# A change to a kernel

A Trainium2 kernel in raw Bass. Each change is traced through the code before it is run; then its result is given, and at the end why.

## The inputs

From the reference program:

~~~python
kernel_name = 'mk_cond_resid_d4_seqx_r8_8d15ba'
~~~

The reference program's inputs, by name, type and shape:

~~~text
x: float32 [128, 32, 128]
cond_1024: float32 [128, 128]
L0_cond_W_f: float32 [128, 128]
L0_cond_b_f: float32 [128]
L0_cond_W_i: float32 [128, 128]
L0_cond_b_i: float32 [128]
L0_cond_W_h: float32 [128, 128]
L0_cond_b_h: float32 [128]
L1_cond_W_router: float32 [8, 256]
L1_cond_router_bias: float32 [8]
L1_cond_s_w1: float32 [2, 256, 128]
L1_cond_s_w3: float32 [2, 256, 128]
L1_cond_s_w2: float32 [2, 128, 256]
L1_cond_r_w1: float32 [8, 128, 128]
L1_cond_r_w2: float32 [8, 128, 128]
L2_cond_weight: float32 [128, 128]
L3_cond_base_layer: float32 [128, 128]
L3_cond_w1: float32 [128, 128]
L3_cond_b1: float32 [128]
L3_cond_w2: float32 [128, 2048]
L3_cond_b2: float32 [2048]
L3_cond_ln_g: float32 [128]
L3_cond_ln_b: float32 [128]
~~~

## The kernel

This version passes the check below. Parts that the changes do not touch are left out, as marked.

~~~python
from contextlib import ExitStack
import concourse.bass as bass
from concourse import mybir
F32 = mybir.dt.float32
F32R = mybir.dt.float32r
BF16 = mybir.dt.bfloat16
ALU = mybir.AluOpType
ACT = mybir.ActivationFunctionType
AX_X = mybir.AxisListType.X
P = 128
B, S = 128, 32
N = B * S
NE, NS = 8, 4
RANK = 8
EPS = 1e-8
LN_EPS = 1e-5
GATE_EPS = 1e-9
BIG = 1e30
BANK = 512
TILES = ((0, 512), (512, 1024), (1536, 1024), (2560, 1024), (3584, 512))
NT = len(TILES)
T = 1024
TB = T // S
PAD = S + 1
NK = NS + NE
LAG = 3
NTT = N // P
GP = B // 16
V_BF, V_BI, V_BH, V_LNG, V_LNB, V_B1, V_B2 = 0, 1, 2, 3, 4, 5, 6
V_COLS = V_B2 + 2 * RANK
AHEAD = 3
UP, SIDE, XUP, XDOWN, DOWN = 0, NS, 2 * NS, 2 * NS + NE, 2 * NS + 2 * NE
SPLIT_BLOCKS = 2 * NS + NE
SPLITS = ((), (5, 6, 7, 8, 9, 10), (4, 5, 6, 7, 8, 9, 10),
          (2, 3, 4, 5, 6, 7, 8, 9, 10), (4, 5, 6, 7, 8, 9, 10))
SPLIT_LIST = [(t, k) for t in range(len(TILES)) for k in SPLITS[t]]
W1C = (3 * NS + 2 * NE) * P
WARM = 7
WARM_AE, WARM_H, WARM_XA = 5, 3, 5
LATE = 3
GATES_AT = (3, 2, 2, 2, 2)
MOD_AT, RANK_AT, LAST_AT = (4, 4, 4, 4, 4), (6, 6, 6, 6, 7), (8, 8, 8, 8, 9)
SIGMOID_AT = (9, 9, 9, 9, 9)
INITIAL_AT, SCALING_AT, ADD_AT, WEIGH_AT, HIDDEN_AT = (
    (3, 1, 1, 1, 1), (4, 2, 2, 2, 2), (5, 3, 3, 3, 3), (5, 4, 4, 4, 4), (6, 6, 6, 6, 6))
ROUND_X0_AT, SPLIT_X0_AT = (6, 6, 6, 6, 6), (8, 8, 8, 8, 8)
ROUND_X1_AT, SPLIT_X1_AT = (8, 8, 8, 8, 8), (9, 9, 9, 9, 9)
XBT_AT = 8
C1_AT = 1
USES = ["f0", "i0", "c0", "f1", "i1", "ae", "xb", "logits0"]
for _t in range(NT):
    for _k in range(NK):
        if _k == GATES_AT[_t]:
            USES.append(f"gates{_t}")
        if _t > 0 or _k >= NS:
            USES.append(f"z{_t}.{_k}")
        if _k < NS:
            USES.append(f"g{_t}.{_k}")
        if _t == 0 and _k == C1_AT:
# ... lines 60 to 71 left out
PAIRS = 3
PLACE = {name: (i % PAIRS, i // PAIRS) for i, name in enumerate(USES)}
UP_BANK, SIDE_BANK = slice(0, BANK), slice(BANK, 2 * BANK)
def build(nc, xT, w0, w1, w2, w3, cond, condT, wr, vec, rbias, outT, gates_dram):
    with ExitStack() as ctx:
        def sb(name, shape, dt=F32):
            return ctx.enter_context(nc.sbuf_tensor(name, shape, dt))
        def sem(name):
            return ctx.enter_context(nc.semaphore(name))
        X = sb("X", [P, N])
        xs_hi = [sb(f"xs_hi{i}", [P, T], F32R) for i in range(2)]
        xs_lo = [sb(f"xs_lo{i}", [P, T], F32R) for i in range(2)]
        w1_hi = sb("w1_hi", [P, SPLIT_BLOCKS * P], F32R)
        w1_lo = sb("w1_lo", [P, SPLIT_BLOCKS * P], F32R)
# ... lines 86 to 106 left out
        w3_sb = sb("w3_sb", [P, P + 2 * P * RANK])
        XA = sb("XA", [P, T])
        XBT = sb("XBT", [P, T])
# ... lines 110 to 119 left out
        BT = P // S
# ... lines 121 to 128 left out
        hT = sb("hT", [P, B])
# ... lines 130 to 138 left out
        w1_raw = post[:, 0:SPLIT_BLOCKS * P]
        XB = X[:, TILES[LATE][0]:TILES[LATE][0] + T]
        gate_rows = [g_rows[:, e, :] for e in range(5)] + [w3_sb[:, P + i * T:P + (i + 1) * T] for i in range(2)]
        ROWS = len(gate_rows)
# ... lines 143 to 156 left out
            def steps(self, padded):
                return padded.rearrange("p (b s) -> p b s", s=PAD)[:, :, 1:PAD]
# ... lines 159 to 170 left out
        pair = [ctx.enter_context(nc.psum_tensor(f"pair{i}", [P, T], F32)) for i in range(PAIRS)]
        acc = ctx.enter_context(nc.psum_tensor("acc", [P, T], F32))
# ... lines 173 to 178 left out
        blank_ready = sem("blank_ready")
        const_step, ident_ready, tile_mask = sem("const_step"), sem("ident_ready"), sem("tile_mask")
        scan_consts, own_ready, seeded = sem("scan_consts"), sem("own_ready"), sem("seeded")
        filled = [sem(f"pair_filled{i}") for i in range(PAIRS)]
        up_filled, up_drained = sem("up_filled"), sem("up_drained")
        drained = [sem(f"pair_drained{i}") for i in range(PAIRS)]
        fourth_ready, cl_full, cl_spread = sem("fourth_ready"), sem("cl_full"), sem("cl_spread")
        ln_stats, ln_var, ln_log, ln_rs, ln_out = (sem(f"ln{i}") for i in range(5))
        ae_scaled, h_full, h_biased, h_erf = (sem(n) for n in ("ae_scaled", "h_full", "h_biased", "h_erf"))
        xa_full, xa_read = sem("xa_full"), sem("xa_read")
        mod_in, d_full, d_log, d_ready, w2_ready = (
            sem("mod_in"), sem("d_full"), sem("d_log"), sem("d_ready"), sem("w2_ready"))
        gate_sum, log_sum, recip_sum = sem("gate_sum"), sem("log_sum"), sem("recip_sum")
        f_normed, f_padded, info = sem("f_normed"), sem("f_padded"), sem("info")
        init_scan, x_initial, scaling = sem("init_scan"), sem("x_initial"), sem("scaling")
        weighed, hidden, x1_ready = sem("weighed"), sem("hidden"), sem("x1_ready")
        x1_hi, x1_lo = sem("x1_hi"), sem("x1_lo")
        w1_rounded, w1_split = sem("w1_rounded"), sem("w1_split")
        route_step, gates_made = sem("route_step"), sem("gates_made")
        gates_out, gated = sem("gates_out"), sem("gated")
        gates_in = [sem(f"gates_in{e}") for e in range(NE)]
        chunk_done = sem("chunk_done")
        hid_hi, hid_lo = sem("hid_hi"), sem("hid_lo")
        h_added = sem("h_added")
        x0_rounded, x0_split = sem("x0_rounded"), sem("x0_split")
        w0_rounded, w0_split, wd_rounded, wd_split = (
            sem("w0_rounded"), sem("w0_split"), sem("wd_rounded"), sem("wd_split"))
# ... lines 206 to 210 left out
        END = NT - 1
        END_N = TILES[END][1]
        END_PIECES = [(h, slice(h * END_N // 2, (h + 1) * END_N // 2)) for h in range(2)]
        def at(h):
            return slice(h * BANK, h * BANK + END_N // 2)
        def tile(buf, t):
            c0, n = TILES[t]
            return buf[:, c0:c0 + n]
        def by_batch(ap):
            return ap.rearrange("p (b s) -> p b s", s=S)
        def per_batch(tab, c0, n):
            return tab[:, c0 // S:(c0 + n) // S].unsqueeze(2).to_broadcast([P, n // S, S])
        def w1_of(i):
            return w1_hi[:, i * P:(i + 1) * P], w1_lo[:, i * P:(i + 1) * P]
        def w1_third(i):
            return slice(i * NE * P, (i + 1) * NE * P)
        def wait_filled(eng, name):
            s, n = PLACE[name]
            eng.wait_ge(filled[s], n + 1)
            return pair[s], drained[s]
        def wait_drained(eng, name):
            s, n = PLACE[name]
            eng.wait_ge(drained[s], n + 1)
        def take_pair(pe, name):
            s, n = PLACE[name]
            if n > 0:
                pe.wait_ge(drained[s], n)
            return pair[s], filled[s]
        def split_count(t, k):
            return SPLIT_LIST.index((t, k)) + 1
        def wait_x1(eng, t):
            if t < 2:
                eng.wait_ge(x1_ready, t + 1)
            else:
                eng.wait_ge(h_added, 16 * (t - 1))
        block = ctx.enter_context(nc.Block())
        @block.sync
        def _(sp):
            sp.dma_start(w0_sb[:, :], w0).then_inc(w0_in, 16)
            sp.dma_start(condT_sb[:, :], condT).then_inc(small_in, 16)
            sp.dma_start(wr_sb[:, :], wr).then_inc(small_in, 16)
            sp.dma_start(w2_sb[:, :], w2).then_inc(w2_in, 16)
            sp.dma_start(cond_sb[:, :], cond).then_inc(cond_in, 16)
            sp.dma_start(tile(X, 1), tile(xT, 1)).then_inc(x_in[1], 16)
            sp.dma_start(w3_sb[:, :], w3).then_inc(w3_in, 16)
            sp.dma_start(w1_raw[:, w1_third(0)], w1[:, w1_third(0)]).then_inc(w1_in[0], 16)
            sp.dma_start(wd_sb[:, :], w1[:, XDOWN * P:W1C]).then_inc(wd_in, 16)
            sp.dma_start(w1_raw[:, w1_third(1)], w1[:, w1_third(1)]).then_inc(w1_in[1], 16)
            for t in range(2, NT):
                if t != LATE:
                    sp.dma_start(tile(X, t), tile(xT, t)).then_inc(x_in[t], 16)
            for t in range(NT):
                c0, n = TILES[t]
                at = gates_dram[NE * c0:NE * (c0 + n)]
                wait_drained(sp, f"gates{t}")
                sp.dma_start(at.rearrange("(r c) -> r c", c=P), gates_T[0:routes[t].w, :]).then_inc(gates_out, 16)
                sp.wait_ge(gates_out, 16 * (t + 1))
                for e in range(NE):
                    row = t * NE + e
                    if e >= AHEAD:
                        sp.wait_ge(gated, row - AHEAD + 1)
                    elif t > 0:
                        sp.wait_ge(gated, t * NE)
                    if t == 0 and row == 5:
                        sp.wait_ge(xa_full, 1)
                    if t == 0 and row == 6:
                        wait_filled(sp, "xb")
                    sp.dma_start(gate_rows[row % ROWS][:, 0:n], at[e * n:(e + 1) * n].partition_broadcast(P)).then_inc(
                        gates_in[e], 16)
                if t == 0:
                    wait_filled(sp, "xbT")
                    sp.dma_start(tile(X, LATE), tile(xT, LATE)).then_inc(x_in[LATE], 16)
                if t > 0:
                    wait_drained(sp, f"last{t - 1}")
                    sp.dma_start(tile(outT, t - 1), tile(X, t - 1)).then_inc(y_out, 16)
            for h, c in END_PIECES:
                sp.wait_ge(end_y, h + 1)
                sp.dma_start(tile(outT, END)[:, c], tile(X, END)[:, c]).then_inc(y_out, 16)
            sp.wait_ge(y_out, 16 * (NT + 1))
        @block.gpsimd
        def _(pool):
            pool.dma_start(rb_sb[:, :], rbias.partition_broadcast(P)).then_inc(rbias_in, 16)
            nc.gpsimd.memset(eps_c[:, 0:1], EPS).then_inc(const_step, 1)
            nc.gpsimd.memset(eps_c[:, 1:2], LN_EPS).then_inc(const_step, 1)
            nc.gpsimd.memset(ident[:, :], 0.0).then_inc(const_step, 1)
            pool.wait_ge(const_step, 3)
            nc.gpsimd.affine_select(out=ident[:, :], in_=ident[:, :], compare_op=ALU.not_equal, fill=1.0,
                                    base=0, pattern=[[-1, P]], channel_multiplier=1).then_inc(ident_ready, 1)
            nc.gpsimd.memset(of_tile[:, :], 1.0).then_inc(tile_mask, 1)
            pool.wait_ge(tile_mask, 1)
            nc.gpsimd.affine_select(out=of_tile[:, :], in_=of_tile[:, :], compare_op=ALU.is_ge, fill=0.0,
                                    base=0, pattern=[[-BT, NTT]], channel_multiplier=1).then_inc(tile_mask, 1)
            pool.wait_ge(tile_mask, 2)
            nc.gpsimd.affine_select(out=of_tile[:, :], in_=of_tile[:, :], compare_op=ALU.is_ge, fill=0.0,
                                    base=BT - 1, pattern=[[BT, NTT]], channel_multiplier=-1).then_inc(tile_mask, 1)
            def seed(t):
                l, b0 = layer0[t], TILES[t][0] // S
                nc.gpsimd.tensor_copy(l.seeds.rearrange("p (b s) -> p b s", s=PAD)[:, :, 0:1],
                                      condT_sb[:, b0:b0 + l.nb].unsqueeze(2)).then_inc(seeded, 1)
# ... lines 310 to 312 left out
            nc.gpsimd.memset(mask_H[:, :], 1.0).then_inc(scan_consts, 1)
            pool.wait_ge(scan_consts, 4)
            pool.wait_ge(small_in, 16 * 2)
            seed(0)
            nc.gpsimd.memset(ones_R[:, :].rearrange("p (b s) -> p b s", s=PAD)[:, :, 0:1], 1.0).then_inc(scan_consts, 1)
# ... lines 318 to 320 left out
            for e in range(NE):
                nc.gpsimd.memset(rank_e[:, e:e + 1], float(NE - e)).then_inc(scan_consts, 1)
            pool.wait_ge(scan_consts, 8)
            seed(1)
            nc.gpsimd.memset(own[:, :, :], 1.0).then_inc(own_ready, 1)
            pool.wait_ge(own_ready, 1)
            nc.gpsimd.affine_select(out=own[:, :, :], in_=own[:, :, :], compare_op=ALU.is_ge, fill=0.0,
                                    base=0, pattern=[[-RANK, 16], [0, S]], channel_multiplier=1).then_inc(own_ready, 1)
            pool.wait_ge(own_ready, 2)
            nc.gpsimd.affine_select(out=own[:, :, :], in_=own[:, :, :], compare_op=ALU.is_ge, fill=0.0,
                                    base=RANK - 1, pattern=[[RANK, 16], [0, S]],
                                    channel_multiplier=-1).then_inc(own_ready, 1)
            def add_hidden(t):
                pool.wait_ge(x_initial, t + 1)
                pool.wait_ge(hidden, t + 1)
                pool.dma_start(tile(X, t), layer0[t].F, accum_op=ALU.add).then_inc(h_added, 16)
            pool.wait_ge(wd_rounded, 2)
            pool.dma_start(wd_lo[:, :], wd_sb[:, :], accum_op=ALU.add).then_inc(wd_split, 16)
            for t in range(1, NT):
                if t + 1 < NT:
                    pool.wait_ge(init_scan, t + 1)
                    seed(t + 1)
                    add_hidden(t + 1)
        @block.scalar
        def _(a):
            a.dma_start(tile(X, 0), tile(xT, 0)).then_inc(x_in[0], 16)
# ... lines 347 to 349 left out
            a.wait_ge(const_step, 2)
            def gates(t, between=None):
                l = layer0[t]
                if t >= 2:
                    wait_x1(a, t - 1)
                ps, read = wait_filled(a, f"f{t}")
                nc.scalar.activation(l.F, ps[:, 0:l.n], ACT.Sigmoid, bias=vec_sb[:, V_BF:V_BF + 1]).then_inc(read, 1)
                if between is not None:
                    between()
                ps, read = wait_filled(a, f"i{t}")
                nc.scalar.activation(l.G[:, 0:l.n], ps[:, 0:l.n], ACT.Sigmoid,
                                     bias=vec_sb[:, V_BI:V_BI + 1]).then_inc(read, 1)
            def reciprocal(t):
                l = layer0[t]
# ... lines 364 to 367 left out
            def add_eps(t):
                l = layer0[t]
                a.wait_ge(f_normed, t + 1)
                nc.scalar.activation(l.steps(l.fp), l.steps(l.fp), ACT.Identity,
                                     bias=eps_c[:, 0:1]).then_inc(f_padded, 1)
            def scores(t):
                ps, read = wait_filled(a, f"logits{t}")
                nc.scalar.activation(routes[t].flat_S, ps[:, 0:routes[t].w], ACT.Sigmoid).then_inc(read, 1)
            def store_gates(t):
                ps, read = wait_filled(a, f"gates{t}")
                if t > 0:
                    a.wait_ge(gates_out, 16 * t)
                nc.scalar.copy(gates_T[0:routes[t].w, :], ps[0:routes[t].w, 0:P]).then_inc(read, 1)
            def activate(t, k):
                n = TILES[t][1]
                if t == 0 and k < NS:
                    a.wait_ge(up_filled, k + 1)
                    ps = pair[PLACE[f"g0.{k}"][0]][:, UP_BANK]
                    nc.scalar.activation(act[:, k, 0:n], ps, ACT.Silu).then_inc(up_drained, 1)
                    return
                ps, read = wait_filled(a, f"z{t}.{k}")
                old = (t, k - 4) if k >= 4 else (t - 1, k + NK - 4)
                if old[0] >= 1 and old[1] in SPLITS[old[0]]:
                    a.wait_ge(hid_lo, split_count(*old))
                elif old[0] >= 0:
                    a.wait_ge(chunk_done, old[0] * NK + old[1] + 1)
                nc.scalar.activation(act[:, k % 4, 0:n], ps[:, 0:n], ACT.Silu if k < NS else ACT.Gelu).then_inc(read, 1)
            def round_hidden(t, k):
                n = TILES[t][1]
                if k < NS:
                    wait_drained(a, f"g{t}.{k}")
                else:
                    a.wait_ge(gated, t * NE + k - NS + 1)
                c = split_count(t, k)
                if c > LAG:
                    old = SPLIT_LIST[c - 1 - LAG]
                    a.wait_ge(chunk_done, old[0] * NK + old[1] + 1)
                i = (split_count(t, k) - 1) % LAG
                nc.scalar.copy(h_hi[:, i, 0:n], act[:, k % 4, 0:n]).then_inc(hid_hi, 1)
            def round_first_input(t):
                a.wait_ge(x_in[t], 16)
                if t > 2:
                    wait_filled(a, f"c{t - 1}")
                nc.scalar.copy(x0_hi[:, 0:TILES[t][1]], tile(X, t)).then_inc(x0_rounded, 1)
            def round_input(t):
                wait_x1(a, t)
                if t >= 3:
                    wait_filled(a, f"z{t - 2}.{NK - 1}")
                nc.scalar.copy(xs_hi[t % 2][:, 0:TILES[t][1]], tile(X, t)).then_inc(x1_hi, 1)
            def round_w1(i):
                a.wait_ge(w1_in[i], 16)
                nc.scalar.copy(w1_hi[:, w1_third(i)], w1_raw[:, w1_third(i)]).then_inc(w1_rounded, 1)
            def scale_cond():
                ps, _ = wait_filled(a, "ae")
                nc.scalar.activation(aeT[:, :], ps[:, 0:B], ACT.Identity, bias=vec_sb[:, V_LNB:V_LNB + 1],
                                     scale=vec_sb[:, V_LNG:V_LNG + 1]).then_inc(ae_scaled, 1)
            def hidden_erf():
                a.wait_ge(h_full, 1)
                ps = pair[PLACE["ae"][0]][:, BANK:BANK + B]
                nc.scalar.activation(h_z, ps, ACT.Identity, bias=vec_sb[:, V_B1:V_B1 + 1]).then_inc(h_biased, 1)
                a.wait_ge(h_biased, 1)
                nc.scalar.activation(h_e, h_z, ACT.Erf, scale=0.5 ** 0.5).then_inc(h_erf, 1)
            def generated(ps, dst, col):
                for r in range(RANK):
                    done = nc.scalar.activation(dst.rearrange("p (b r) -> p r b", r=RANK)[:, r, :],
                                                ps[:, r * B:(r + 1) * B], ACT.Identity, scale=0.5,
                                                bias=vec_sb[:, col + r:col + r + 1])
                return done
            def output(t):
                n = TILES[t][1]
                ps, read = wait_filled(a, f"last{t}")
                nc.scalar.copy(tile(X, t), ps[:, 0:n]).then_inc(read, 1)
            gates(0)
            a.preload_act_table_set("natural_log_exp_and_others")
# ... lines 442 to 444 left out
            a.wait_ge(d_full, 1)
            nc.scalar.activation(dT[:, :], d_ps, ACT.Ln, bias=eps_c[:, 0:1]).then_inc(d_log, 1)
            a.wait_ge(ln_log, 1)
            nc.scalar.activation(rs[:, 1:2], rs[:, 0:1], ACT.Exp, scale=-0.5).then_inc(ln_rs, 1)
            a.wait_ge(d_log, 1)
            nc.scalar.activation(dT[:, :], dT[:, :], ACT.Exp, scale=-0.5).then_inc(d_ready, 1)
            add_eps(0)
            a.preload_act_table_set("sigmoid_and_others")
            scale_cond()
            gates(1, hidden_erf)
            ps, read = wait_filled(a, "xb")
            generated(ps, XB, V_B2 + RANK).then_inc(read, 1)
            scores(0)
            nc.scalar.copy(w0_hi[:, :], w0_sb[:, :]).then_inc(w0_rounded, 1)
            for t in range(NT):
                if t + 1 < NT:
                    a.preload_act_table_set("natural_log_exp_and_others")
                    reciprocal(t + 1)
                a.preload_act_table_set("silu_and_others")
                for k in range(NS):
                    if k == GATES_AT[t]:
                        store_gates(t)
                    activate(t, k)
                    if t == 0 and k == 1:
                        a.wait_ge(xa_full, 1)
                        generated(acc, XA[:, :], V_B2).then_inc(xa_read, 1)
                    if k - 1 in SPLITS[t]:
                        round_hidden(t, k - 1)
                    if k == (2 if t == 0 else 1) and t + 1 < NT:
                        add_eps(t + 1)
                a.preload_act_table_set("gelu_and_others")
                for k in range(NS, NK):
                    activate(t, k)
                    if k - 1 in SPLITS[t]:
                        round_hidden(t, k - 1)
                    if k == ROUND_X0_AT[t] and t + 2 < NT:
                        round_first_input(t + 2)
                    if t == 0:
                        if k == XBT_AT:
                            ps, read = wait_filled(a, "xbT")
                            nc.scalar.copy(XBT[:, :], ps[:, :]).then_inc(read, 1)
                        if k in (7, 8):
                            round_w1(k - 7)
# ... lines 488 to 506 left out
        def _(v):
            nc.vector.memset(blank, 0.0).then_inc(blank_ready, 1)
            v.wait_ge(ident_ready, 1)
            nc.vector.tensor_reduce(fourth[:, :], ident[:, :].rearrange("p (t q) -> p q t", q=BT), AX_X,
                                    ALU.add).then_inc(fourth_ready, 1)
            v.wait_ge(fourth_ready, 1)
            nc.vector.tensor_copy(quarter[:, :, :],
# ... lines 514 to 532 left out
            def candidate(t):
                l = layer0[t]
                ps, read = wait_filled(v, f"c{t}")
                wait_drained(v, f"i{t}")
                nc.vector.scalar_tensor_tensor(out=l.C, in0=ps[:, 0:l.n], scalar=vec_sb[:, V_BH:V_BH + 1],
                                               in1=l.G[:, 0:l.n], op0=ALU.add, op1=ALU.mult).then_inc(read, 1)
            def normalise(t):
                normalise_forget(t)
                normalise_input(t)
            def normalise_forget(t):
                l = layer0[t]
                v.wait_ge(recip_sum, t + 1)
                nc.vector.tensor_tensor(l.steps(l.fp), by_batch(l.F), by_batch(l.Sum[:, 0:l.n]),
                                        ALU.mult).then_inc(f_normed, 1)
            def normalise_input(t):
                l = layer0[t]
                wait_drained(v, f"c{t}")
                nc.vector.tensor_tensor(l.C, l.C, l.Sum[:, 0:l.n], ALU.mult).then_inc(info, 1)
            def scan_initial(t):
                l = layer0[t]
                v.wait_ge(f_padded, t + 1)
                v.wait_ge(seeded, t + 1)
                v.wait_ge(info, t + 1)
                nc.vector.tensor_tensor_scan(l.Sum, l.fp, l.seeds, 0.0, ALU.mult, ALU.add).then_inc(init_scan, 1)
            def scan_scaling(t):
                l = layer0[t]
                nc.vector.tensor_tensor_scan(l.G[:, ::-1], l.fp[:, ::-1], l.ones[:, ::-1], 1.0, ALU.mult,
                                             ALU.add).then_inc(scaling, 1)
            def add_initial(t):
                l = layer0[t]
                v.wait_ge(init_scan, t + 1)
                nc.vector.tensor_tensor(by_batch(tile(X, t)), by_batch(tile(X, t)), l.steps(l.Sum),
                                        ALU.add).then_inc(x_initial, 1)
            def weigh(t):
                l = layer0[t]
                v.wait_ge(scaling, t + 1)
                nc.vector.tensor_tensor(by_batch(l.C), by_batch(l.C), l.steps(l.G), ALU.mult).then_inc(weighed, 1)
            def accumulate(t):
                l = layer0[t]
                v.wait_ge(weighed, t + 1)
                nc.vector.tensor_tensor_scan(l.F, l.mask, l.C, 0.0, ALU.mult, ALU.add).then_inc(hidden, 1)
            def first_residual(t):
                l = layer0[t]
                v.wait_ge(hidden, t + 1)
                v.wait_ge(x_initial, t + 1)
                nc.vector.tensor_tensor(tile(X, t), tile(X, t), l.F, ALU.add).then_inc(x1_ready, 1)
            def split_input(t):
                n = TILES[t][1]
                v.wait_ge(x1_hi, t)
                nc.vector.tensor_tensor(xs_lo[t % 2][:, 0:n], tile(X, t), xs_hi[t % 2][:, 0:n].bitcast(F32),
                                        ALU.subtract).then_inc(x1_lo, 1)
            def split_w1(i):
                v.wait_ge(w1_rounded, i + 1)
                c = w1_third(i)
                nc.vector.tensor_tensor(w1_lo[:, c], w1_raw[:, c], w1_hi[:, c].bitcast(F32),
                                        ALU.subtract).then_inc(w1_split, 1)
            steps = [0]
            def link(ins):
                beside(ins)
                v.wait_ge(route_step, steps[0])
            def beside(ins):
                steps[0] += 1
                ins.then_inc(route_step, 1)
            def over_e(r, m):
                return m.unsqueeze(2).to_broadcast([P, r.nt, NE])
            def each_t(r, m):
                return m.unsqueeze(1).to_broadcast([P, r.nt, NE])
# ... lines 600 to 605 left out
            def route_first(t):
                r = routes[t]
                wait_drained(v, f"logits{t}")
                link(nc.vector.tensor_tensor(r.SEL, r.S, each_t(r, rb_sb[:, :]), ALU.add))
                best(r, r.OH1, r.red[:, 0, :], r.red[:, 1, :])
            def route_second(t):
                r = routes[t]
                link(nc.vector.scalar_tensor_tensor(out=r.SEL, in0=r.OH1, scalar=-BIG, in1=r.SEL,
                                                    op0=ALU.mult, op1=ALU.add))
                best(r, r.OH2, r.red[:, 2, :], r.red[:, 3, :])
            def route_gates(t):
                r = routes[t]
                total, share, half = r.red[:, 4, :], r.red[:, 5, :], r.red[:, 0, :]
                link(nc.vector.tensor_tensor(r.OH1, r.OH1, r.OH2, ALU.add))
                link(nc.vector.tensor_tensor(r.TMP, r.S, r.OH1, ALU.mult))
                link(nc.vector.tensor_reduce(total, r.TMP, AX_X, ALU.add))
                beside(nc.vector.tensor_scalar(half, total, GATE_EPS, 0.5, ALU.is_le, ALU.mult))
                link(nc.vector.tensor_scalar(share, total, GATE_EPS, None, ALU.add))
                link(nc.vector.reciprocal(share, share))
                link(nc.vector.scalar_tensor_tensor(out=share, in0=total, scalar=GATE_EPS, in1=share,
                                                    op0=ALU.is_gt, op1=ALU.mult))
                beside(nc.vector.tensor_tensor(r.TMP, r.TMP, over_e(r, share), ALU.mult))
                link(nc.vector.tensor_tensor(r.OH1, r.OH1, over_e(r, half), ALU.mult))
                if t > 0:
                    wait_filled(v, f"gates{t - 1}")
                nc.vector.tensor_tensor(r.out, r.TMP, r.OH1, ALU.add).then_inc(gates_made, 1)
            def multiply(t, k):
                n = TILES[t][1]
                if t == 0 and k < NS:
                    v.wait_ge(up_drained, k + 1)
                    ps, read = wait_filled(v, f"g0.{k}")
                    nc.vector.scalar_tensor_tensor(out=act[:, k, 0:n], in0=ps[:, SIDE_BANK], scalar=0.5,
                                                   in1=act[:, k, 0:n], op0=ALU.mult, op1=ALU.mult).then_inc(read, 1)
                    return
                wait_drained(v, f"z{t}.{k}")
                h = act[:, k % 4, 0:n]
                if k >= NS:
                    e = k - NS
                    v.wait_ge(gates_in[e], 16 * (t + 1))
                    nc.vector.tensor_tensor(h, h, gate_rows[(t * NE + e) % ROWS][:, 0:n], ALU.mult).then_inc(gated, 1)
                    return
                ps, read = wait_filled(v, f"g{t}.{k}")
                nc.vector.scalar_tensor_tensor(out=h, in0=ps[:, 0:n], scalar=0.5, in1=h, op0=ALU.mult,
                                               op1=ALU.mult).then_inc(read, 1)
            def split_hidden(t, k):
                n = TILES[t][1]
                c = split_count(t, k)
                i = (c - 1) % LAG
                v.wait_ge(hid_hi, c)
                nc.vector.tensor_tensor(h_lo[:, i, 0:n], act[:, k % 4, 0:n], h_hi[:, i, 0:n].bitcast(F32),
                                        ALU.subtract).then_inc(hid_lo, 1)
            def split_first_input(t):
                n = TILES[t][1]
                v.wait_ge(x0_rounded, t - 1)
                nc.vector.tensor_tensor(x0_lo[:, 0:n], tile(X, t), x0_hi[:, 0:n].bitcast(F32),
                                        ALU.subtract).then_inc(x0_split, 1)
# ... lines 662 to 668 left out
            def modulate(t):
                c0, n = TILES[t]
                v.wait_ge(x2_ready, t + 1)
                nc.vector.tensor_tensor(by_batch(xm[:, 0:n]), by_batch(tile(X, t)), per_batch(ysT, c0, n),
                                        ALU.mult).then_inc(xm_ready, 1)
# ... lines 674 to 682 left out
            def mask_rank(t):
                n = TILES[t][1]
                if t == 0:
                    v.wait_ge(own_ready, 3)
                else:
                    wait_filled(v, f"last{t - 1}")
                ps, read = wait_filled(v, f"rank{t}")
                nc.vector.tensor_tensor(um[:, 0:n].rearrange("p (g n) -> p g n", n=BANK),
                                        ps[:, 0:n].rearrange("p (g n) -> p g n", n=BANK),
                                        own[:, :, :].rearrange("p b s -> p (b s)").unsqueeze(1)
                                        .to_broadcast([P, n // BANK, BANK]), ALU.mult).then_inc(read, 1)
            modulation()
            sum_gates(0)
# ... lines 696 to 711 left out
            nc.vector.scalar_tensor_tensor(out=hT[:, :], in0=h_e, scalar=1.0, in1=h_z, op0=ALU.add,
                                           op1=ALU.mult).then_inc(wait_filled(v, "ae")[1], 1)
            weigh(0)
            accumulate(0)
            first_residual(0)
            sum_gates(1)
            v.wait_ge(rbias_in, 16)
            route_first(0)
            route_second(0)
            route_gates(0)
            normalise_forget(1)
            for t in range(NT):
                more = t + 1 < NT
                if t > 0 and more:
                    normalise(t + 1)
                for k in range(NK):
                    if t > 0 and k == MOD_AT[t] + 1:
                        third_residual(t - 1)
                    if t > 0 and k == RANK_AT[t] + 1:
                        mask_rank(t - 1)
                    multiply(t, k)
                    if k - 1 in SPLITS[t]:
                        split_hidden(t, k - 1)
                    if t == 0 and k == 2:
                        v.wait_ge(w0_rounded, 1)
                        nc.vector.tensor_tensor(w0_lo[:, :], w0_sb[:, :], w0_hi[:, :].bitcast(F32),
                                                ALU.subtract).then_inc(w0_split, 1)
                    if t > 0:
                        if k == 0:
                            second_residual(t - 1)
                        if k == 1:
# ... lines 743 to 764 left out
                        if k == SIGMOID_AT[t]:
                            route_first(t + 1)
                            if t + 2 < NT:
                                sum_gates(t + 2)
                            route_second(t + 1)
                        if k == SIGMOID_AT[t] + 1 and t + 2 < NT:
                            candidate(t + 2)
                        if k == SIGMOID_AT[t] + 2:
                            route_gates(t + 1)
                    if t == 0 and k in (9, 10):
                        split_w1(k - 9)
            c0, n = TILES[END]
            for h, c in END_PIECES:
                p0, pn = c0 + c.start, c.stop - c.start
                v.wait_ge(chunk_done, NT * NK)
                wait_filled(v, f"last{END - 1}")
                nc.vector.scalar_tensor_tensor(out=tile(X, END)[:, c], in0=acc[:, c], scalar=0.25, in1=tile(X, END)[:, c],
                                               op0=ALU.mult, op1=ALU.add).then_inc(end_x2, 1)
                v.wait_ge(end_x2, h + 1)
                nc.vector.tensor_tensor(by_batch(xm[:, c]), by_batch(tile(X, END)[:, c]), per_batch(ysT, p0, pn),
                                        ALU.mult).then_inc(end_xm, 1)
            ps = pair[PLACE[f"mod{END}"][0]]
            for h, c in END_PIECES:
# ... lines 788 to 791 left out
                v.wait_ge(end_mul, h + 1)
                nc.vector.tensor_tensor(tile(X, END)[:, c], tile(X, END)[:, c], xm[:, c], ALU.add).then_inc(end_x3, 1)
            ps = pair[PLACE[f"rank{END}"][0]]
            for h, c in END_PIECES:
# ... lines 796 to 799 left out
        def _(pe):
            def pieces(n):
                return [slice(i, i + BANK) for i in range(0, n, BANK)]
            def split_product(ps, w_hi, w_lo, x_hi, x_lo, n, first=True, last=True, before_lo=None):
                for w, x in ((w_hi, x_hi), (w_lo, x_hi), (w_hi, x_lo)):
                    if x is x_lo and before_lo is not None:
                        before_lo()
                    for c in pieces(n):
                        mm = nc.tensor.matmul(ps[:, c], w, x[:, c], start=first and w is w_hi and x is x_hi,
                                              stop=last and x is x_lo)
                return mm
            def whole_product(ps, w, x, n, first=True, last=True):
                for c in pieces(n):
                    mm = nc.tensor.matmul(ps[:, c], w, x[:, c], start=first, stop=last)
                return mm
            def project(t, m):
                ps, full = take_pair(pe, f"{'fic'[m]}{t}")
                pe.wait_ge(x_in[t], 16)
                c = slice(m * P, (m + 1) * P)
                if t < 2:
                    whole_product(ps, w0_sb[:, c], tile(X, t), TILES[t][1]).then_inc(full, 1)
                else:
                    pe.wait_ge(w0_split, 1)
                    pe.wait_ge(x0_split, t - 1)
                    split_product(ps, w0_hi[:, c], w0_lo[:, c], x0_hi, x0_lo, TILES[t][1]).then_inc(full, 1)
            def logits(t):
                r = routes[t]
                t0 = TILES[t][0] // P
                ps, full = take_pair(pe, f"logits{t}")
                nc.tensor.matmul(ps[:, 0:r.w], quarter[:, :, :].rearrange("p q s -> p (q s)"),
                                 cl_sb[:, t0:t0 + r.nt, :].rearrange("p t e -> p (t e)"), start=True, stop=False)
                wait_x1(pe, t)
                for i in range(r.nt):
                    mm = nc.tensor.matmul(ps[:, i * NE:(i + 1) * NE], X[:, (t0 + i) * P:(t0 + i + 1) * P],
                                          wr_sb[:, 0:NE], start=False, stop=(i == r.nt - 1))
                mm.then_inc(full, 1)
            def raw_of(i):
                return w1_raw[:, i * P:(i + 1) * P]
            def fill(t, k):
                n = TILES[t][1]
                up, side = (UP + k if k < NS else XUP + k - NS), SIDE + k
                if t == 0 and k < NS:
                    ps, full = take_pair(pe, f"g0.{k}")
                    if k == 0:
                        pe.wait_ge(w1_in[0], 16)
                    whole_product(ps[:, UP_BANK], raw_of(up), tile(X, 0), n).then_inc(up_filled, 1)
                    whole_product(ps[:, SIDE_BANK], raw_of(side), tile(X, 0), n).then_inc(full, 1)
                    return
                ps, full = take_pair(pe, f"z{t}.{k}")
                if t == 0:
                    if k == NS:
                        pe.wait_ge(w1_in[1], 16)
                    whole_product(ps, raw_of(up), tile(X, 0), n).then_inc(full, 1)
                else:
                    if k == 0:
                        pe.wait_ge(x1_hi, t)
                        pe.wait_ge(w1_split, 1)
                    if t == 1 and k == NS:
                        pe.wait_ge(w1_split, 2)
                    split_product(ps, *w1_of(up), xs_hi[t % 2], xs_lo[t % 2], n,
                                  before_lo=(lambda: pe.wait_ge(x1_lo, t)) if k == 0 else None).then_inc(full, 1)
                if k >= NS:
                    return
                ps, full = take_pair(pe, f"g{t}.{k}")
                split_product(ps, *w1_of(side), xs_hi[t % 2], xs_lo[t % 2], n).then_inc(full, 1)
            def collect(t, k, half=None):
                n = TILES[t][1]
                first, last = k == 0, k == NK - 1
                if k < NS:
                    wait_drained(pe, f"g{t}.{k}")
                else:
                    pe.wait_ge(gated, t * NE + k - NS + 1)
                i = NE + k if k < NS else k - NS
                if k not in SPLITS[t]:
                    mm = whole_product(acc, wd_sb[:, i * P:(i + 1) * P], act[:, k % 4, :], n, first, last)
                else:
                    count, w = split_count(t, k), slice(i * P, (i + 1) * P)
                    i = (count - 1) % LAG
                    pe.wait_ge(hid_hi, count)
                    if count == 1:
                        pe.wait_ge(wd_rounded, 1)
                        pe.wait_ge(wd_split, 16)
                    mm = split_product(acc, wd_hi[:, w], wd_lo[:, w], h_hi[:, i, :], h_lo[:, i, :], n, first, last,
                                       before_lo=lambda: pe.wait_ge(hid_lo, split_count(t, k)))
                mm.then_inc(chunk_done, 1)
            def transpose_gates(t):
                r = routes[t]
                ps, full = take_pair(pe, f"gates{t}")
                pe.wait_ge(gates_made, t + 1)
                nc.tensor.transpose(ps[0:r.w, 0:P], r.by_e, ident[:, :]).then_inc(full, 1)
            def modulated(t):
                n = TILES[t][1]
                ps, full = take_pair(pe, f"mod{t}")
                pe.wait_ge(xm_ready, t + 1)
                whole_product(ps, w2_sb[:, 0:P], xm, n).then_inc(full, 1)
            def grouped(ps, w, x, c0, n, first=True, last=True):
                for c in pieces(n):
                    g = (c0 + c.start) // BANK
                    mm = nc.tensor.matmul(ps[:, c], w[:, g * P:(g + 1) * P], x[:, c], start=first, stop=last)
                return mm
            def rank_products(t):
                c0, n = TILES[t]
                ps, full = take_pair(pe, f"rank{t}")
                if t == 0:
                    pe.wait_ge(xa_read, 1)
                pe.wait_ge(x3_ready, t + 1)
                grouped(ps, XA, tile(X, t), c0, n).then_inc(full, 1)
            def last_products(t):
                c0, n = TILES[t]
                ps, full = take_pair(pe, f"last{t}")
                if t == 0:
                    pe.wait_ge(w2_ready, 1)
                    wait_drained(pe, "xbT")
                whole_product(ps, w2_sb[:, P:2 * P], tile(X, t), n, last=False)
                wait_drained(pe, f"rank{t}")
                grouped(ps, XBT, um, c0, n, first=False).then_inc(full, 1)
            def generate(i, ps, full):
                for r in range(RANK):
                    c = P + (i * RANK + r) * P
                    mm = nc.tensor.matmul(ps[:, r * B:(r + 1) * B], w3_sb[:, c:c + P], hT[:, :], start=True, stop=True)
                mm.then_inc(full, 1)
            def keep_warm(count):
                for i in range(count):
                    nc.tensor.matmul(acc[:, NE:BANK], blank[:, 0:P], blank[:, NE:BANK], start=True, stop=True)
            pe.wait_ge(blank_ready, 1)
            for i in range(WARM):
                nc.tensor.matmul(acc[:, 0:BANK], blank[:, 0:P], blank[:, :], start=True, stop=True)
            pe.wait_ge(w0_in, 16)
            for m in range(3):
                project(0, m)
            pe.wait_ge(small_in, 16 * 2)
            nc.tensor.matmul(cl_ps, condT_sb[:, :], wr_sb[:, NE:2 * NE], start=True, stop=True).then_inc(cl_full, 1)
            pe.wait_ge(mod_in, 3)
            nc.tensor.matmul(d_ps, wsq[:, :], ysq[:, :], start=True, stop=True).then_inc(d_full, 1)
            for m in range(2):
                project(1, m)
# ... lines 936 to 939 left out
            ps, full = take_pair(pe, "ae")
            nc.tensor.transpose(ps[:, 0:P], xn[:, :], ident[:, :]).then_inc(full, 1)
            keep_warm(WARM_H)
            pe.wait_ge(ae_scaled, 1)
            pe.wait_ge(w3_in, 16)
            nc.tensor.matmul(ps[:, BANK:BANK + B], w3_sb[:, 0:P], aeT[:, :], start=True, stop=True).then_inc(h_full, 1)
            keep_warm(WARM_XA)
            wait_drained(pe, "ae")
            pe.wait_ge(d_ready, 1)
            ps, full = take_pair(pe, "xb")
            generate(1, ps, full)
            generate(0, acc, xa_full)
            logits(0)
            for t in range(NT):
                for k in range(NK):
                    if k == GATES_AT[t]:
                        transpose_gates(t)
                    fill(t, k)
                    if t == 0 and k == C1_AT:
                        project(1, 2)
                    if k == 0:
                        if t > 0:
                            for i in range(NK - LAG, NK):
                                collect(t - 1, i)
                    if k >= LAG:
                        if k == LAG and t == 0:
                            pe.wait_ge(xa_read, 1)
                        if k == LAG and t > 0:
                            pe.wait_ge(x2_ready, t)
                        if t == 0 and k == LAG:
                            pe.wait_ge(wd_in, 16)
                        collect(t, k - LAG)
                    if t == 0:
                        if k == XBT_AT:
                            wait_drained(pe, "xb")
                            ps, full = take_pair(pe, "xbT")
                            for g in range(GP):
                                mm = nc.tensor.transpose(ps[:, g * P:(g + 1) * P], XB[:, g * P:(g + 1) * P], ident[:, :])
                            mm.then_inc(full, 1)
                    else:
                        if k == MOD_AT[t]:
                            modulated(t - 1)
                        if k == RANK_AT[t]:
                            rank_products(t - 1)
# ... lines 984 to 998 left out
            for h, c in END_PIECES:
                pe.wait_ge(end_xm, h + 1)
                nc.tensor.matmul(ps[:, at(h)], w2_sb[:, 0:P], xm[:, c], start=True, stop=True).then_inc(end_mod, 1)
            ps, _ = take_pair(pe, f"rank{END}")
            for h, c in END_PIECES:
                pe.wait_ge(end_x3, h + 1)
                nc.tensor.matmul(ps[:, at(h)], XA[:, g], tile(X, END)[:, c], start=True, stop=True).then_inc(end_rank, 1)
            ps, _ = take_pair(pe, f"last{END}")
            for h, c in END_PIECES:
                nc.tensor.matmul(ps[:, at(h)], w2_sb[:, P:2 * P], tile(X, END)[:, c], start=True, stop=False)
                pe.wait_ge(end_um, h + 1)
                nc.tensor.matmul(ps[:, at(h)], XBT[:, g], um[:, c], start=False, stop=True).then_inc(end_last, 1)
def kernel(x, cond_1024, L0_cond_W_f, L0_cond_b_f, L0_cond_W_i, L0_cond_b_i, L0_cond_W_h, L0_cond_b_h,
           L1_cond_W_router, L1_cond_router_bias, L1_cond_s_w1, L1_cond_s_w3, L1_cond_s_w2, L1_cond_r_w1,
# ... lines 1013 to 1017 left out
    def a(v):
        return np.asarray(v)
    def blocks(w):
        return [w[i].T for i in range(w.shape[0])]
# ... lines 1022 to 1041 left out
    args = [nc.dram_tensor(name, v.shape, mybir.dt.from_np(v.dtype), kind="ExternalInput").ap()
            for name, v in arrays.items()]
    out = nc.dram_tensor("outT", (P, N), F32, kind="ExternalOutput").ap()
    gates_dram = nc.dram_tensor("gates_dram", (NE * N,), F32, kind="Internal").ap()
# ... lines 1046 to 1049 left out
~~~

## The check

Each version is built for the chip and then run in the instruction-level simulator with its race detector on. The run must end, and the outputs must be finite and agree with the reference within bounds. A version can fail by a data race, a semaphore race, a deadlock, NaN or inf, wrong values, a read of memory that it has not written, or a refusal by the build. The simulator fills memory that was never written with NaN and refuses most reads of bytes that still belong to an earlier tile. The race detector takes semaphore waits and drains, with what follows from them, as order. Queue order serves between TensorE's matmuls and transposes, except in the row-tile case below; on another engine it does not order a compute instruction's write after an earlier compute instruction's read, whatever the distance. It also counts as data races, when nothing orders them, two engines on one PSUM bank and 32-partition quadrant, reads included; two matmuls from different row tiles of one tiling mode into one bank and quadrant; and two Pool instructions in which different Q7 cores both read or both write the same 16 partitions, the cores being counted from each operand's start partition. A wait on an engine's compute instruction covers its earlier compute instructions. Most reads of SBUF or PSUM bytes last written under another tensor's name are refused, padding included.

## Change 1, to the kernel above

~~~diff
--- before.py
+++ after.py
@@ -36,7 +36,7 @@
 SPLIT_LIST = [(t, k) for t in range(len(TILES)) for k in SPLITS[t]]
 W1C = (3 * NS + 2 * NE) * P
 WARM = 7
-WARM_AE, WARM_H, WARM_XA = 5, 3, 5
+WARM_AE, WARM_H, WARM_XA = 5, 1, 1
 LATE = 3
 GATES_AT = (3, 2, 2, 2, 2)
 MOD_AT, RANK_AT, LAST_AT = (4, 4, 4, 4, 4), (6, 6, 6, 6, 7), (8, 8, 8, 8, 9)
@@ -47,7 +47,7 @@
 ROUND_X1_AT, SPLIT_X1_AT = (8, 8, 8, 8, 8), (9, 9, 9, 9, 9)
 XBT_AT = 8
 C1_AT = 1
-USES = ["f0", "i0", "c0", "f1", "i1", "ae", "xb", "logits0"]
+USES = ["f0", "i0", "c0", "f1", "i1", "ae", "logits0"]
 for _t in range(NT):
     for _k in range(NK):
         if _k == GATES_AT[_t]:
@@ -185,7 +185,7 @@
         fourth_ready, cl_full, cl_spread = sem("fourth_ready"), sem("cl_full"), sem("cl_spread")
         ln_stats, ln_var, ln_log, ln_rs, ln_out = (sem(f"ln{i}") for i in range(5))
         ae_scaled, h_full, h_biased, h_erf = (sem(n) for n in ("ae_scaled", "h_full", "h_biased", "h_erf"))
-        xa_full, xa_read = sem("xa_full"), sem("xa_read")
+        factors_made, factors_read = sem("factors_made"), sem("factors_read")
         mod_in, d_full, d_log, d_ready, w2_ready = (
             sem("mod_in"), sem("d_full"), sem("d_log"), sem("d_ready"), sem("w2_ready"))
         gate_sum, log_sum, recip_sum = sem("gate_sum"), sem("log_sum"), sem("recip_sum")
@@ -193,7 +193,7 @@
         init_scan, x_initial, scaling = sem("init_scan"), sem("x_initial"), sem("scaling")
         weighed, hidden, x1_ready = sem("weighed"), sem("hidden"), sem("x1_ready")
         x1_hi, x1_lo = sem("x1_hi"), sem("x1_lo")
-        w1_rounded, w1_split = sem("w1_rounded"), sem("w1_split")
+        w1_rounded, w1_split = sem("w1_rounded"), [sem(f"w1_split{i}") for i in range(2)]
         route_step, gates_made = sem("route_step"), sem("gates_made")
         gates_out, gated = sem("gates_out"), sem("gated")
         gates_in = [sem(f"gates_in{e}") for e in range(NE)]
@@ -272,9 +272,7 @@
                     elif t > 0:
                         sp.wait_ge(gated, t * NE)
                     if t == 0 and row == 5:
-                        sp.wait_ge(xa_full, 1)
-                    if t == 0 and row == 6:
-                        wait_filled(sp, "xb")
+                        sp.wait_ge(factors_made, 2)
                     sp.dma_start(gate_rows[row % ROWS][:, 0:n], at[e * n:(e + 1) * n].partition_broadcast(P)).then_inc(
                         gates_in[e], 16)
                 if t == 0:
@@ -334,6 +332,9 @@
                 pool.wait_ge(x_initial, t + 1)
                 pool.wait_ge(hidden, t + 1)
                 pool.dma_start(tile(X, t), layer0[t].F, accum_op=ALU.add).then_inc(h_added, 16)
+            for i in range(2):
+                pool.wait_ge(w1_rounded, 2 * (i + 1))
+                pool.dma_start(w1_lo[:, w1_third(i)], w1_raw[:, w1_third(i)], accum_op=ALU.add).then_inc(w1_split[i], 16)
             pool.wait_ge(wd_rounded, 2)
             pool.dma_start(wd_lo[:, :], wd_sb[:, :], accum_op=ALU.add).then_inc(wd_split, 16)
             for t in range(1, NT):
@@ -417,6 +418,7 @@
             def round_w1(i):
                 a.wait_ge(w1_in[i], 16)
                 nc.scalar.copy(w1_hi[:, w1_third(i)], w1_raw[:, w1_third(i)]).then_inc(w1_rounded, 1)
+                nc.scalar.mul(w1_lo[:, w1_third(i)], w1_raw[:, w1_third(i)], -1.0).then_inc(w1_rounded, 1)
             def scale_cond():
                 ps, _ = wait_filled(a, "ae")
                 nc.scalar.activation(aeT[:, :], ps[:, 0:B], ACT.Identity, bias=vec_sb[:, V_LNB:V_LNB + 1],
@@ -451,9 +453,10 @@
             add_eps(0)
             a.preload_act_table_set("sigmoid_and_others")
             scale_cond()
-            gates(1, hidden_erf)
-            ps, read = wait_filled(a, "xb")
-            generated(ps, XB, V_B2 + RANK).then_inc(read, 1)
+            hidden_erf()
+            gates(1)
+            a.wait_ge(factors_made, 1)
+            generated(acc, XB, V_B2 + RANK).then_inc(factors_read, 1)
             scores(0)
             nc.scalar.copy(w0_hi[:, :], w0_sb[:, :]).then_inc(w0_rounded, 1)
             for t in range(NT):
@@ -466,11 +469,11 @@
                         store_gates(t)
                     activate(t, k)
                     if t == 0 and k == 1:
-                        a.wait_ge(xa_full, 1)
-                        generated(acc, XA[:, :], V_B2).then_inc(xa_read, 1)
+                        a.wait_ge(factors_made, 2)
+                        generated(acc, XA[:, :], V_B2).then_inc(factors_read, 1)
                     if k - 1 in SPLITS[t]:
                         round_hidden(t, k - 1)
-                    if k == (2 if t == 0 else 1) and t + 1 < NT:
+                    if k == (1 if t == 0 else 1) and t + 1 < NT:
                         add_eps(t + 1)
                 a.preload_act_table_set("gelu_and_others")
                 for k in range(NS, NK):
@@ -581,11 +584,6 @@
                 v.wait_ge(x1_hi, t)
                 nc.vector.tensor_tensor(xs_lo[t % 2][:, 0:n], tile(X, t), xs_hi[t % 2][:, 0:n].bitcast(F32),
                                         ALU.subtract).then_inc(x1_lo, 1)
-            def split_w1(i):
-                v.wait_ge(w1_rounded, i + 1)
-                c = w1_third(i)
-                nc.vector.tensor_tensor(w1_lo[:, c], w1_raw[:, c], w1_hi[:, c].bitcast(F32),
-                                        ALU.subtract).then_inc(w1_split, 1)
             steps = [0]
             def link(ins):
                 beside(ins)
@@ -719,7 +717,6 @@
             route_first(0)
             route_second(0)
             route_gates(0)
-            normalise_forget(1)
             for t in range(NT):
                 more = t + 1 < NT
                 if t > 0 and more:
@@ -730,6 +727,8 @@
                     if t > 0 and k == RANK_AT[t] + 1:
                         mask_rank(t - 1)
                     multiply(t, k)
+                    if t == 0 and k == 0:
+                        normalise_forget(1)
                     if k - 1 in SPLITS[t]:
                         split_hidden(t, k - 1)
                     if t == 0 and k == 2:
@@ -771,8 +770,6 @@
                             candidate(t + 2)
                         if k == SIGMOID_AT[t] + 2:
                             route_gates(t + 1)
-                    if t == 0 and k in (9, 10):
-                        split_w1(k - 9)
             c0, n = TILES[END]
             for h, c in END_PIECES:
                 p0, pn = c0 + c.start, c.stop - c.start
@@ -853,9 +850,9 @@
                 else:
                     if k == 0:
                         pe.wait_ge(x1_hi, t)
-                        pe.wait_ge(w1_split, 1)
+                        pe.wait_ge(w1_split[0], 16)
                     if t == 1 and k == NS:
-                        pe.wait_ge(w1_split, 2)
+                        pe.wait_ge(w1_split[1], 16)
                     split_product(ps, *w1_of(up), xs_hi[t % 2], xs_lo[t % 2], n,
                                   before_lo=(lambda: pe.wait_ge(x1_lo, t)) if k == 0 else None).then_inc(full, 1)
                 if k >= NS:
@@ -901,7 +898,7 @@
                 c0, n = TILES[t]
                 ps, full = take_pair(pe, f"rank{t}")
                 if t == 0:
-                    pe.wait_ge(xa_read, 1)
+                    pe.wait_ge(factors_read, 2)
                 pe.wait_ge(x3_ready, t + 1)
                 grouped(ps, XA, tile(X, t), c0, n).then_inc(full, 1)
             def last_products(t):
@@ -913,11 +910,11 @@
                 whole_product(ps, w2_sb[:, P:2 * P], tile(X, t), n, last=False)
                 wait_drained(pe, f"rank{t}")
                 grouped(ps, XBT, um, c0, n, first=False).then_inc(full, 1)
-            def generate(i, ps, full):
+            def generate(i):
                 for r in range(RANK):
                     c = P + (i * RANK + r) * P
-                    mm = nc.tensor.matmul(ps[:, r * B:(r + 1) * B], w3_sb[:, c:c + P], hT[:, :], start=True, stop=True)
-                mm.then_inc(full, 1)
+                    mm = nc.tensor.matmul(acc[:, r * B:(r + 1) * B], w3_sb[:, c:c + P], hT[:, :], start=True, stop=True)
+                mm.then_inc(factors_made, 1)
             def keep_warm(count):
                 for i in range(count):
                     nc.tensor.matmul(acc[:, NE:BANK], blank[:, 0:P], blank[:, NE:BANK], start=True, stop=True)
@@ -946,9 +943,7 @@
             keep_warm(WARM_XA)
             wait_drained(pe, "ae")
             pe.wait_ge(d_ready, 1)
-            ps, full = take_pair(pe, "xb")
-            generate(1, ps, full)
-            generate(0, acc, xa_full)
+            generate(1)
             logits(0)
             for t in range(NT):
                 for k in range(NK):
@@ -957,13 +952,15 @@
                     fill(t, k)
                     if t == 0 and k == C1_AT:
                         project(1, 2)
+                        pe.wait_ge(factors_read, 1)
+                        generate(0)
                     if k == 0:
                         if t > 0:
                             for i in range(NK - LAG, NK):
                                 collect(t - 1, i)
                     if k >= LAG:
                         if k == LAG and t == 0:
-                            pe.wait_ge(xa_read, 1)
+                            pe.wait_ge(factors_read, 2)
                         if k == LAG and t > 0:
                             pe.wait_ge(x2_ready, t)
                         if t == 0 and k == LAG:
@@ -971,7 +968,7 @@
                         collect(t, k - LAG)
                     if t == 0:
                         if k == XBT_AT:
-                            wait_drained(pe, "xb")
+                            pe.wait_ge(factors_read, 1)
                             ps, full = take_pair(pe, "xbT")
                             for g in range(GP):
                                 mm = nc.tensor.transpose(ps[:, g * P:(g + 1) * P], XB[:, g * P:(g + 1) * P], ident[:, :])
~~~

### Trace

1. Hunks in order.
- `WARM_H, WARM_XA` become 1, 1: fewer dummy matmuls into `acc[:, NE:BANK]`.
- `USES` loses `"xb"`, so later names shift by one over the three pairs.
- `xa_full`/`xa_read` become `factors_made`/`factors_read`.
- `w1_split` becomes two semaphores.
- SP waits `factors_made` 2 at row 5 and loses the row 6 wait.
- Pool gains two accumulating DMAs into `w1_lo`.
- ACT `round_w1` also writes `w1_lo = -w1_raw`.
- ACT runs `hidden_erf()` before `gates(1)`; XB is read from `acc`; `add_eps(1)` moves to k=1.
- Vector loses `split_w1`; `normalise_forget(1)` follows `multiply(0, 0)`.
- PE waits `w1_split[i]` at 16; both `generate` calls go to `acc`, the second after `project(1, 2)`.

2. Slots. The list is now f0, i0, c0, f1, i1, ae, logits0, g0.0, g0.1, c1, g0.2, gates0, g0.3. logits0 is index 6, pair 0, n=2, and waits for f0 and f1 drained. g0.0 is pair 1, n=2 (i0, i1). g0.1 is pair 2, n=2 (c0, ae). c1 is pair 0, n=3 and needs `scores(0)`. g0.2 needs g0.0, gates0 needs g0.1, g0.3 needs c1. From c1 onward the distance of three is the same as before, since both names of any later pair shift together. The place of `candidate(1)` is in left-out lines, but g0.3 still follows c1 by three uses, as with xb present.

3. Can the early order lock up? ACT runs `scale_cond`, `hidden_erf`, `gates(1)`, then waits `factors_made` 1. PE issues ae, then the h matmul after `ae_scaled`, then waits ae drained. Vector's hT instruction drains ae after Erf on ACT. f1 and i1 were projected before ae. `generate(1)` waits for ae drained and `d_ready`, neither of which needs `gates(1)`. ACT then reaches `factors_read` 1, and `scores(0)` gets logits0. The chain goes forward.

4. `acc` as a shared target. `generate(1)` writes 8 × 128 = 1024 columns, both banks. Could it overwrite `cl_ps` or `d_ps` while they are read? Their placement is left out. `d_ps` is read by Ln, and `d_ready` is incremented by a later ACT instruction. A vector reader of `cl_ps` before hT is covered by the ae wait, and an ACT reader before the `dT` exponent by `d_ready`. The removed `take_pair(pe, "xb")` wait concerned only f0 and f1 on pair 0, which `logits(0)` still waits for.

5. Second factor. `pe.wait_ge(factors_read, 1)` precedes `generate(0)`, and the count sits on the last of eight ACT reads, covering the other seven. ACT then waits `factors_made` 2 after `activate(0, 1)`, whose `up_filled` 2 PE gives in `fill(0, 1)`, before `generate(0)`. PE's route there needs c1's slot, from `scores(0)`, already issued on ACT. First `collect` at k=3 waits `factors_read` 2, so no accumulation meets the read of XA. Each semaphore has one incrementing engine, so no count is ambiguous.

6. w3 reuse. Row 5 covers `w3_sb` columns 128–1151, the weights of `generate(0)`; row 6 covers 1152–2175, those of `generate(1)`. SP's single wait at 2 precedes both DMAs, and hT is read only by these products. Does SP stall a producer? At row 5 it also needs `gated` 3, from k=6 of tile 0, well after k=1. No lock here.

7. XB. The transpose at k=8 waits `factors_read` 1, given by the activation that ends the writes of XB. The reload of that X tile still waits for `xbT` filled. `rank_products(0)` waits 2 for XA. These are closed.

8. `normalise_forget(1)` waits `recip_sum` 2, from ACT's `reciprocal(1)` before its k loop. It follows `multiply(0, 0)`, which needs `up_drained` 1 from `activate(0, 0)`. ACT's `add_eps(1)` at k=1 waits `f_normed` 2; vector needs only ACT's k=0 for that. No cycle arises. `scan_initial(1)` still waits `f_padded` 2.

9. The w1 split. ACT writes w1_hi as count 1 and w1_lo = −hi (rounded to F32R) as count 2; the second third gives 3 and 4. Pool waits 2, then 4, so the DMA adds raw onto −hi, leaving raw − hi. Casting and accumulating are tied to DMAs issued from GpSimd, as the Trainium skill's DMA page states, and this one is on Pool. Its warning on accumulates concerns other accesses of the same bytes: ACT's write is waited for and PE reads only after 16. The two DMAs touch different thirds and have separate semaphores.

10. Pool order. The w1 DMAs stand before the wd one and `seed(2)`. Pool's waits end with ACT's k=8 of tile 0. wd_split is first needed by `collect(1, 5)`, and `seed(2)` by `scan_initial(2)` in tile 1; nothing ACT needs through k=8 of tile 0 follows on Pool in the printed lines.

11. Removed vector waits. `split_w1` waited `w1_rounded`; at k=9 `multiply` waits z0.9 drained by ACT, which follows both `round_w1` calls. Nothing else printed is lost. On PE, w1_hi is ordered through Pool's wait and the DMA's 16.

12. Does anything overwrite `post` while the new DMAs read `w1_raw`? The other views of `post` are left out. Take xm and um as candidates. xm is first written after `x2_ready` 1. Second residual is partly unseen, but the tile 0 sum needs `collect(0, 11)`, issued after `fill(1, 0)` and hence after `w1_split[0]`. um waits for rank0 at k=6 of tile 1, after `fill(1, 4)` and its `w1_split[1]` wait. xm over the first third and um over the second would be ordered. xm over the second third would lack a printed order against DMA 1. `h_hi` in tile 1 starts with chunk 5, after `fill(1, 4)`, and is ordered either way. No printed line puts xm over the second third.

13. Weighing. No cycle, wrong value or ambiguous count is found. The riskiest new access is the asynchronous read of `w1_raw`; for the second half `pe.wait_ge(w1_split[1], 16)` ahead of the rank products closes it for um and `h_hi`, and `w1_split[0]` closes the first half. The unseen layout of `post` leaves some chance of a data race. The forecast is that the version should pass.

Verdict before the run: it passes the check (chance of passing: 80 in 100).

### Result

The version passed the check. It also gave the right result on a Trainium2 chip.

## Why change 1 passed

A near version failed with a semaphore race:

~~~text
SemaphoreRace: PE (I-1536) waits for semaphore $164 w1_split >= 16, which can be met by Pool (I-215) (incremented it to 16) and also by Pool (I-217) (incremented it to 32): on hardware the wait may pass after either.
~~~

From that version to this one (the hunks that bear on the fault; 11 others are left out):

~~~diff
--- before.py
+++ after.py
@@ -194,5 +194,5 @@
         weighed, hidden, x1_ready = sem("weighed"), sem("hidden"), sem("x1_ready")
         x1_hi, x1_lo = sem("x1_hi"), sem("x1_lo")
-        w1_rounded, w1_split = sem("w1_rounded"), sem("w1_split")
+        w1_rounded, w1_split = sem("w1_rounded"), [sem(f"w1_split{i}") for i in range(2)]
         route_step, gates_made = sem("route_step"), sem("gates_made")
         gates_out, gated = sem("gates_out"), sem("gated")
@@ -337,5 +335,5 @@
             for i in range(2):
                 pool.wait_ge(w1_rounded, 2 * (i + 1))
-                pool.dma_start(w1_lo[:, w1_third(i)], w1_raw[:, w1_third(i)], accum_op=ALU.add).then_inc(w1_split, 16)
+                pool.dma_start(w1_lo[:, w1_third(i)], w1_raw[:, w1_third(i)], accum_op=ALU.add).then_inc(w1_split[i], 16)
             pool.wait_ge(wd_rounded, 2)
             pool.dma_start(wd_lo[:, :], wd_sb[:, :], accum_op=ALU.add).then_inc(wd_split, 16)
@@ -853,7 +851,7 @@
                     if k == 0:
                         pe.wait_ge(x1_hi, t)
-                        pe.wait_ge(w1_split, 16)
+                        pe.wait_ge(w1_split[0], 16)
                     if t == 1 and k == NS:
-                        pe.wait_ge(w1_split, 32)
+                        pe.wait_ge(w1_split[1], 16)
                     split_product(ps, *w1_of(up), xs_hi[t % 2], xs_lo[t % 2], n,
                                   before_lo=(lambda: pe.wait_ge(x1_lo, t)) if k == 0 else None).then_inc(full, 1)
~~~

The easiest place to break was the pair of Pool DMAs that now form `w1_lo`. Pool issues the second after `pool.wait_ge(w1_rounded, 2 * (i + 1))` at 4, a wait on ACT only; it never waits for the first DMA to land. Both can therefore be in flight at once.

The near version had both add 16 to one `w1_split`, and PE waited for 16 and later 32. Its message says that the wait for 16 can be met by Pool I-215 or by Pool I-217. These are the DMAs of the two thirds: the loop over `i` is the only printed increment of `w1_split` in that version, it is on Pool, and its two steps of 16 give the message's 16 and 32.

The rule is in the message, and the Trainium skill's DMA page agrees: engines finish independently, so increments of a second DMA can fill the first one's count. PE could then read `w1_lo` before the first third has landed.

The passing version makes `[sem(f"w1_split{i}") for i in range(2)]`, increments `w1_split[i]`, and waits for 16 on each. Only one DMA can supply each count.

In the kernel before the change, Vector's `split_w1` supplied both counts with ordinary in-order instructions. The 11 other hunks between the near version and this one are not printed; the message names only `w1_split`.

The trace in hindsight. Step 9 decided it: "The two DMAs touch different thirds and have separate semaphores". It did not say why separation is needed.

Step 5 is false in its reason: "Each semaphore has one incrementing engine, so no count is ambiguous". The near version's `w1_split` had one issuing engine, Pool, and its wait for 16 was still ambiguous between I-215 and I-217. The counts of `factors_made` and `factors_read` hold because PE and ACT compute instructions supply them, with waits between the two uses.

Steps 2 and 6 recount correctly: `g0.3` is index 12 on pair 0, and row 5 starts at column 128.

Steps 4, 8, 10 and 12 rested partly on left-out lines: `cl_ps` and `d_ps` placement, `reciprocal`, the scan calls, the views of `post`. The pass shows that the detector found no race there.

To carry over. When a split done by in-order compute instructions becomes several accumulating DMAs, check whether two can be in flight on one semaphore with an intermediate wait; one issuing engine does not make that count unambiguous.
